# Moving two tail down-projection evacuations from Vector to Scalar and GpSimd, and reordering loop and tail work

A Trainium2 kernel in raw Bass, reviewed for correctness before it was run.

## The reference

~~~python
import numpy as np
import jax
import jax.numpy as jnp
def _softmax(x, axis=-1):
    return jax.nn.softmax(x, axis=axis)
def _gelu(x):
    return jax.nn.gelu(x, approximate=True)
def _silu(x):
    return jax.nn.silu(x)
def _sigmoid(x):
    return jax.nn.sigmoid(x)
def _layernorm(x, axis=-1, eps=1e-05):
    m = jnp.mean(x, axis=axis, keepdims=True)
    v = jnp.var(x, axis=axis, keepdims=True)
    return (x - m) / jnp.sqrt(v + eps)
def _scatter_add(tgt, idx, src, axis=0):
    return tgt.at[idx].add(src)
def _segment_sum(src, seg, n):
    return jax.ops.segment_sum(src, seg, n)
kernel_name = 'mk_decoder_postln_d1_seqx_r4_d3e54d'
def setup_inputs(seed: int=0):
    np.random.seed(seed)
    _w = jnp.asarray
    def _rec_inputs():
        import jax
        import jax.numpy as jnp
        _rk = jax.random.key(seed)
        x = 0.0001212 + 1 * jax.random.normal(jax.random.fold_in(_rk, 1), (8, 256, 512), jnp.float32)
        _lenS = 256 - jax.random.randint(jax.random.fold_in(_rk, 7), (8,), 0, max(1, 256 // 4) + 1, jnp.int32)
        _lenS2 = 256 - jax.random.randint(jax.random.fold_in(_rk, 8), (8,), 0, max(1, 256 // 4) + 1, jnp.int32)
        _ctx_2048P = jax.random.normal(jax.random.fold_in(_rk, 11), (8, 16, 512), jnp.float32)
        _ctx_2048c = jax.random.dirichlet(jax.random.fold_in(_rk, 511), 0.3 * jnp.ones((16,), jnp.float32), (8, 256))
        _ctx_2048t = jnp.einsum('bsk,bkd->bsd', _ctx_2048c, _ctx_2048P)
        _ctx_2048t = _ctx_2048t * jax.lax.rsqrt(jnp.mean(jnp.square(_ctx_2048t)) + 1e-12) * 0.953939
        ctx_2048 = 0.000173663 + 1.0001 * (_ctx_2048t + 0.3 * jax.random.normal(jax.random.fold_in(_rk, 611), (8, 256, 512), jnp.float32))
        return (x, ctx_2048)
    x, ctx_2048 = _rec_inputs()
    def _L0_attn_setup():
        import jax, jax.numpy as jnp
        import numpy as np
        EPS = 1e-05
        def _linear_scan(a, b):
            def combine(c1, c2):
                a1, b1 = c1
                a2, b2 = c2
                return (a2 * a1, a2 * b1 + b2)
            _, h = jax.lax.associative_scan(combine, (a, b), axis=1)
            return h
        key = jax.random.key(seed)
        ks = jax.random.split(key, 6)
        B, S, D = (4, 1024, 512)
        scale = 1.0 / np.sqrt(D)
        x = jax.random.normal(ks[0], (B, S, D), dtype=jnp.float32)
        Wi = jax.random.normal(ks[1], (D, D), dtype=jnp.float32) * scale
        Wf = jax.random.normal(ks[2], (D, D), dtype=jnp.float32) * scale
        Wg = jax.random.normal(ks[3], (D, D), dtype=jnp.float32) * scale
        w_norm = jnp.ones((D,), dtype=jnp.float32)
        Wo = jax.random.normal(ks[4], (D, D), dtype=jnp.float32) * scale
        return {'x': x, 'Wi': Wi, 'Wf': Wf, 'Wg': Wg, 'w_norm': w_norm, 'Wo': Wo}
    _L0_attn_all = _L0_attn_setup()
    _L0_attn_in = {k: v for k, v in _L0_attn_all.items() if k in ('Wi', 'Wf', 'Wg', 'w_norm', 'Wo')}
    del _L0_attn_all
    def _L0_xattn_setup():
        import jax, jax.numpy as jnp
        import numpy as np
        B_DIM, T_DIM, C_DIM = (16, 256, 512)
        def _wkv(w, u, k, v):
            Bn, Tn, Cn = k.shape
            NEG_INF = jnp.float32(-1e+38)
            def step(carry, kv_t):
                p, q, o = carry
                kt, vt = kv_t
                no = jnp.maximum(o, u + kt)
                A = jnp.exp(o - no)
                E = jnp.exp(u + kt - no)
                y = (A * p + E * vt) / (A * q + E)
                no2 = jnp.maximum(w + o, kt)
                A2 = jnp.exp(w + o - no2)
                E2 = jnp.exp(kt - no2)
                return ((A2 * p + E2 * vt, A2 * q + E2, no2), y)
            init = (jnp.zeros((Bn, Cn), k.dtype), jnp.zeros((Bn, Cn), k.dtype), jnp.full((Bn, Cn), NEG_INF, k.dtype))
            kT = jnp.moveaxis(k, 1, 0)
            vT = jnp.moveaxis(v, 1, 0)
            _, yT = jax.lax.scan(step, init, (kT, vT))
            return jnp.moveaxis(yT, 0, 1)
        key = jax.random.key(seed)
        k1, k2, k3, k4 = jax.random.split(key, 4)
        w = -jnp.exp(jax.random.normal(k1, (C_DIM,), jnp.float32))
        u = jax.random.normal(k2, (C_DIM,), jnp.float32)
        k = jax.random.normal(k3, (B_DIM, T_DIM, C_DIM), jnp.float32)
        v = jax.random.normal(k4, (B_DIM, T_DIM, C_DIM), jnp.float32)
        return {'B': B_DIM, 'T': T_DIM, 'C': C_DIM, 'w': w, 'u': u, 'k': k, 'v': v}
    _L0_xattn_all = _L0_xattn_setup()
    _L0_xattn_in = {k: v for k, v in _L0_xattn_all.items() if k in ('w', 'u')}
    del _L0_xattn_all
    def _L0_ffn_setup():
        import jax, jax.numpy as jnp
        import numpy as np
        QMAX = 127.0
        EPS = 1e-08
        def _quant_dequant(v, axis):
            scale = jnp.max(jnp.abs(v), axis=axis, keepdims=True) / QMAX
            scale = jnp.maximum(scale, EPS)
            q = jnp.clip(jnp.round(v / scale), -QMAX, QMAX)
            return q * scale
        def _ste(v, axis):
            return v + jax.lax.stop_gradient(_quant_dequant(v, axis) - v)
        key = jax.random.key(seed)
        k1, k2, k3 = jax.random.split(key, 3)
        H, I = (512, 1408)
        x = jax.random.normal(k1, (4, 512, H), dtype=jnp.float32)
        w_gate_up = jax.random.normal(k2, (2 * I, H), dtype=jnp.float32) * H ** (-0.5)
        w_down = jax.random.normal(k3, (H, I), dtype=jnp.float32) * I ** (-0.5)
        return {'x': x, 'w_gate_up': w_gate_up, 'w_down': w_down}
    _L0_ffn_all = _L0_ffn_setup()
    _L0_ffn_in = {k: v for k, v in _L0_ffn_all.items() if k in ('w_gate_up', 'w_down')}
    del _L0_ffn_all
    return {'x': x, 'ctx_2048': ctx_2048, 'L0_attn_Wi': _L0_attn_in['Wi'], 'L0_attn_Wf': _L0_attn_in['Wf'], 'L0_attn_Wg': _L0_attn_in['Wg'], 'L0_attn_w_norm': _L0_attn_in['w_norm'], 'L0_attn_Wo': _L0_attn_in['Wo'], 'L0_xattn_w': _L0_xattn_in['w'], 'L0_xattn_u': _L0_xattn_in['u'], 'L0_ffn_w_gate_up': _L0_ffn_in['w_gate_up'], 'L0_ffn_w_down': _L0_ffn_in['w_down']}
def reference(x, ctx_2048, L0_attn_Wi, L0_attn_Wf, L0_attn_Wg, L0_attn_w_norm, L0_attn_Wo, L0_xattn_w, L0_xattn_u, L0_ffn_w_gate_up, L0_ffn_w_down):
    import jax
    import jax.numpy as jnp
    def _L0_attn_ref(x, Wi, Wf, Wg, w_norm, Wo):
        import jax, jax.numpy as jnp
        import numpy as np
        EPS = 1e-05
        def _linear_scan(a, b):
            def combine(c1, c2):
                a1, b1 = c1
                a2, b2 = c2
                return (a2 * a1, a2 * b1 + b2)
            _, h = jax.lax.associative_scan(combine, (a, b), axis=1)
            return h
        i = jnp.einsum('bsd,ed->bse', x, Wi)
        f = jnp.einsum('bsd,ed->bse', x, Wf)
        g = jnp.einsum('bsd,ed->bse', x, Wg)
        logf = jax.nn.log_sigmoid(f)
        a = jnp.exp(logf)
        b = jax.nn.silu(i) * (1.0 - a)
        h = _linear_scan(a, b)
        xg = h * (g * jax.nn.sigmoid(g))
        var = jnp.mean(jnp.square(xg), axis=-1, keepdims=True)
        y = xg * jax.lax.rsqrt(var + EPS) * w_norm
        return jnp.einsum('bse,de->bsd', y, Wo)
    def _L0_xattn_ref(B, T, C, w, u, k, v):
        import jax, jax.numpy as jnp
        import numpy as np
        B_DIM, T_DIM, C_DIM = (16, 256, 512)
        def _wkv(w, u, k, v):
            Bn, Tn, Cn = k.shape
            NEG_INF = jnp.float32(-1e+38)
            def step(carry, kv_t):
                p, q, o = carry
                kt, vt = kv_t
                no = jnp.maximum(o, u + kt)
                A = jnp.exp(o - no)
                E = jnp.exp(u + kt - no)
                y = (A * p + E * vt) / (A * q + E)
                no2 = jnp.maximum(w + o, kt)
                A2 = jnp.exp(w + o - no2)
                E2 = jnp.exp(kt - no2)
                return ((A2 * p + E2 * vt, A2 * q + E2, no2), y)
            init = (jnp.zeros((Bn, Cn), k.dtype), jnp.zeros((Bn, Cn), k.dtype), jnp.full((Bn, Cn), NEG_INF, k.dtype))
            kT = jnp.moveaxis(k, 1, 0)
            vT = jnp.moveaxis(v, 1, 0)
            _, yT = jax.lax.scan(step, init, (kT, vT))
            return jnp.moveaxis(yT, 0, 1)
        return _wkv(w, u, k, v)
    def _L0_ffn_ref(x, w_gate_up, w_down):
        import jax, jax.numpy as jnp
        import numpy as np
        QMAX = 127.0
        EPS = 1e-08
        def _quant_dequant(v, axis):
            scale = jnp.max(jnp.abs(v), axis=axis, keepdims=True) / QMAX
            scale = jnp.maximum(scale, EPS)
            q = jnp.clip(jnp.round(v / scale), -QMAX, QMAX)
            return q * scale
        def _ste(v, axis):
            return v + jax.lax.stop_gradient(_quant_dequant(v, axis) - v)
        I = w_down.shape[1]
        xq = _ste(x, axis=-1)
        w1q = _ste(w_gate_up, axis=-1)
        gate_up = jnp.einsum('bsh,oh->bso', xq, w1q)
        gate, up = (gate_up[..., :I], gate_up[..., I:])
        h = jax.nn.silu(gate) * up
        hq = _ste(h, axis=-1)
        w2q = _ste(w_down, axis=-1)
        return jnp.einsum('bsi,oi->bso', hq, w2q)
    x = _layernorm(x + _L0_attn_ref(x, L0_attn_Wi, L0_attn_Wf, L0_attn_Wg, L0_attn_w_norm, L0_attn_Wo), axis=-1)
    x = _layernorm(x + _L0_xattn_ref(8, 256, 512, L0_xattn_w, L0_xattn_u, x, ctx_2048), axis=-1)
    x = _layernorm(x + _L0_ffn_ref(x, L0_ffn_w_gate_up, L0_ffn_w_down), axis=-1)
    return x
_drawn_inputs = setup_inputs
def setup_inputs(seed=0):
    import zlib
    import numpy as np
    out = dict(_drawn_inputs(seed))
    spreads = {'L0_attn_w_norm': (1.0, 0.2)}
    factors = {}
    for name, (base, spread) in spreads.items():
        noise = np.random.default_rng([zlib.crc32(name.encode()), seed]).standard_normal(out[name].shape)
        drawn = base * np.exp(spread * noise) if base else spread * noise
        out[name] = jnp.asarray(drawn.astype(out[name].dtype))
    for name, factor in factors.items():
        out[name] = (out[name] * factor).astype(out[name].dtype)
    return out
~~~

## The kernel before

This version passed the check below.

Parts that the change does not touch are left out, as marked.

~~~python
import concourse.bass as bass
from concourse import mybir
from contextlib import ExitStack
F32 = mybir.dt.float32
F32R = mybir.dt.float32r
F16 = mybir.dt.float16
BF16 = mybir.dt.bfloat16
ALU = mybir.AluOpType
ACT = mybir.ActivationFunctionType
AX = mybir.AxisListType
P = 128
BATCHES, T, D, I = 8, 256, 512, 1408
DB = D // P
TB = T // P
IB = I // P
TILES = BATCHES * TB
TAIL = TILES - 5
EPS = 1e-5
QMAX = 127.0
QEPS = 1e-8
HALF = 1536.0
ROUND = float(3 * 2 ** 22 + 0x6600)
CHUNKS = [(0, 512), (512, 512), (1024, I - 1024)]
NC = len(CHUNKS)
PARTS = [(0, (IB + 1) // 2), ((IB + 1) // 2, IB // 2)]
UP_LOADS = 2 * IB // 2
LOADS = UP_LOADS + DB
RING = 3
ROWS = 2 * IB + DB
LOAD_AT = [0, 1, 2, 3, 4, 5, 6, 7, UP_LOADS, UP_LOADS + 1, 8, 9, 10, UP_LOADS + 2, UP_LOADS + 3]
HOMES = [0, 1, 2, 0, 1, 2, 0, 1, RING, RING + 1, 2, 0, 1, 2, 1]
SPREADS = [(0, IB, 6), (IB, 2 * IB, LOADS - 2), (2 * IB, ROWS, LOADS)]
PROJ = 6
U_CAP, U_FREE = 72.0, 16.0
def decoder_layer(nc, xT, x, cT, wfT, wiT, wgT, w_norm, woT, w, u, w_gate_up, w_down, out,
                  scratch):
    ctx = ExitStack()
    with ctx:
        def sb(name, shape, dt=F32):
            return ctx.enter_context(nc.sbuf_tensor(name, shape, dt))
        def sem(name):
            return ctx.enter_context(nc.semaphore(name))
# ... lines 43 to 126 left out
        proj_ps = ctx.enter_context(nc.psum_tensor("proj_ps", [P, 2, 512], F32))
        turn_ps = ctx.enter_context(nc.psum_tensor("turn_ps", [P, 1024], F32))
        slot_ps = ctx.enter_context(nc.psum_tensor("slot_ps", [P, 2, 1024], F32))
# ... lines 130 to 163 left out
        def turned_hidden(n, t, part):
            if isinstance(n, int) and n >= TAIL:
                return proj_ps[:, part, 0:PARTS[part][1] * P // 2].bitcast(F16)
            return part_16((t + 1 + NC) % 2, part)
        def down_ps(n, t):
            if isinstance(n, int) and n > TAIL:
                return turn_ps[:, (1 - t) * 512:(1 - t) * 512 + D]
            return slot_ps[:, (t + NC) % 2, 0:D]
        def z3_of(n, t):
            if isinstance(n, int) and n >= TILES - 2:
                return x1[:, t, :]
# ... lines 175 to 185 left out
        OUT_PROJ = 3
# ... lines 187 to 274 left out
        mlp_done = sem("mlp_done")
        gate_scaled = sem("gate_scaled")
        mlp_read = sem("mlp_read")
        silu_ready = sem("silu_ready")
        hid_ready = sem("hid_ready")
        hid_max_ready = sem("hid_max_ready")
        hid_top_ready = sem("hid_top_ready")
        hid_scale_ready = sem("hid_scale_ready")
        hid_rec_ready = sem("hid_rec_ready")
        hid_inv_ready = sem("hid_inv_ready")
        hid_rounded = sem("hid_rounded")
        hq_turned = sem("hq_turned")
        hq_ready = sem("hq_ready")
        down_done = sem("down_done")
        down_read = sem("down_read")
        z3_ready = sem("z3_ready")
        stats3_ready = sem("stats3_ready")
        mv3_ready = sem("mv3_ready")
        ve3_ready = sem("ve3_ready")
        rstd3_ready = sem("rstd3_ready")
        neg_mean3_ready = sem("neg_mean3_ready")
        shift3_ready = sem("shift3_ready")
        y3_ready = sem("y3_ready")
        out_stored = [sem(f"out_stored{par}") for par in range(2)]
        block = ctx.enter_context(nc.Block())
        @block.sync
        def _(sp):
            def load_xT(b):
                wait(sp, h_ready, b)
                sp.dma_start(forget[:, :, :], xT[b]).then_inc(xT_loaded, 16)
            def load_x(b):
# ... lines 306 to 359 left out
            def store(n, b, par):
                sp.wait_ge(y3_ready, n + 1)
                sp.dma_start(out[b, par], z3_of(n, par)).then_inc(out_stored[par], 16)
            def iteration(b, more=True):
                store(b * TB - 2, b - 1, 0)
# ... lines 365 to 418 left out
            for par in range(2):
                sp.wait_ge(out_stored[par], 16 * BATCHES)
        @block.tensor
        def _(pe):
# ... lines 423 to 488 left out
            def turn_inputs(b):
# ... lines 490 to 496 left out
                last.then_inc(xq_turned, 1)
            def mlp_up(b, par, t, chunks=range(NC)):
                n = b * TB + t
                for c in chunks:
# ... lines 501 to 513 left out
                    elif c == 1:
# ... lines 515 to 518 left out
                        else:
                            wait(pe, down_read, n - 1)
                    else:
                        pe.wait_ge(mlp_read, n * NC + 1)
# ... lines 523 to 547 left out
            def mlp_down(n, t, parts=(0, 1)):
                if isinstance(n, int) and n > TAIL:
# ... lines 550 to 552 left out
                    if n > TAIL + 2:
                        pe.wait_ge(down_read, n - 1)
                elif parts[0] == 0:
                    pe.wait_ge(mlp_read, chunks_read(n))
                for part in parts:
                    first, count = PARTS[part]
                    pe.wait_ge(hq_ready, 2 * n + part + 1)
                    for i in range(first, first + count):
                        last = nc.tensor.matmul(down_ps(n, t), hqT[:, i, :], w2q[:, i, :],
                                                start=(i == 0), stop=(i == IB - 1))
                if parts[-1] == 1:
                    last.then_inc(down_done, 1)
            def turn_rows(q):
                pe.wait_ge(rows_rounded, q + 1)
# ... lines 567 to 593 left out
            def warm_up():
                for _ in range(40):
                    nc.tensor.transpose(proj_ps[:, 0, 0:P // 2].bitcast(F16), identity16[:, :],
                                        identity16[:, :])
            def keep_busy(count, spare=slot_ps[:, 0, 512:512 + P // 2]):
                for _ in range(count):
                    nc.tensor.transpose(spare.bitcast(F16), identity16[:, :], identity16[:, :])
            def iteration(b, par):
                n = b * TB
                mlp_up(b, par, 0, [0])
                mlp_up(b, par, 0, [1])
                turn_keys(b + 1, 0)
                turn_keys(b + 1, 1)
                mlp_up(b, par, 0, [2])
                project(b + 2, 0)
                project(b + 2, 1)
                project(b + 2, 2)
                turn_hidden(n - 1, 1, 0)
                turn_hidden(n - 1, 1, 1)
                project(b + 2, 3)
                mlp_down(n - 1, 1)
                project(b + 2, 4)
                project(b + 2, 5)
                mlp_up(b, par, 1, [0])
                mlp_up(b, par, 1, [1])
                mlp_up(b, par, 1, [2])
                turn_values(b + 1, 0)
                turn_values(b + 1, 1)
                turn_hidden(n, 0, 0)
                turn_hidden(n, 0, 1)
                project_out(b + 2, 0)
                sum_squares(b + 2)
                project_out(b + 2, 1)
                mlp_down(n, 0, (0,))
                turn_inputs(b + 1)
                mlp_down(n, 0, (1,))
            pe.wait_ge(identity_ready, 1)
            warm_up()
            warm_up()
# ... lines 633 to 674 left out
            turn_keys(1, 1)
            mlp_up(0, 0, 0, [0])
            turn_rows(13)
            project(2, 1)
# ... lines 679 to 743 left out
        def _(act):
            def read_projection(b, k):
# ... lines 746 to 754 left out
                if m == 0:
                    nc.scalar.activation(dst[:, e, :], src, ACT.Tanh, bias=zero_bias[:, :],
                                         scale=0.5).then_inc(proj_read, 1)
                else:
                    nc.scalar.activation(dst[:, e, :], src, ACT.Silu,
                                         bias=zero_bias[:, :]).then_inc(proj_read, 1)
            def forget_gate(b):
                act.wait_ge(proj_read, b * PROJ + 2)
                nc.scalar.activation(forget[:, :, :], forget[:, :, :], ACT.Identity,
                                     bias=gate_bias[:, :], scale=0.5).then_inc(forget_ready, 1)
            def split_x(b):
                act.wait_ge(xT_loaded, b * 16 + 16)
                wait(act, proj_done, b * PROJ)
                nc.scalar.activation(x_high[:, :, :], forget[:, :, :], ACT.Identity,
                                     bias=zero_bias[:, :]).then_inc(x_high_ready, 1)
            def split_states(b):
                act.wait_ge(xg_ready, b + 1)
                wait(act, wo_done, b * TB)
                nc.scalar.activation(xg_high[:, :, :], inp[:, :, :], ACT.Identity,
                                     bias=zero_bias[:, :]).then_inc(xg_high_ready, 1)
            def split_half(k):
                m, half = k
# ... lines 777 to 788 left out
            def square(b):
                act.wait_ge(xg_ready, b + 1)
                nc.scalar.activation(sq[:, :, :], inp[:, :, :], ACT.Square,
                                     bias=zero_bias[:, :]).then_inc(sq_ready, 1)
            def exponential(b, h):
                act.wait_ge(k_turned, 2 * b + h + 1)
# ... lines 795 to 798 left out
                for c in range(2 * h, 2 * h + 2):
                    last = nc.scalar.activation(num[:, c, :], turn_feat[:, c, :], ACT.Exp,
                                                bias=key_bias[:, c:c + 1])
                last.then_inc(e_copy_ready, 1)
                for c in range(2 * h, 2 * h + 2):
                    last = nc.scalar.activation(turn_feat[:, c, :], turn_feat[:, c, :], ACT.Exp,
                                                bias=key_bias[:, c:c + 1])
                last.then_inc(e_ready, 1)
            def logarithm(b, h):
                act.wait_ge(den_ready, 2 * b + h + 1)
                nc.scalar.activation(blocks(rec_copy, h), blocks(den, h), ACT.Ln,
                                     bias=zero_bias[:, :]).then_inc(ln_ready, 1)
            def reciprocal(b, h):
                act.wait_ge(ln_ready, 2 * b + h + 1)
                nc.scalar.activation(blocks(rec_copy, h), blocks(rec_copy, h), ACT.Exp,
                                     bias=zero_bias[:, :], scale=-1.0).then_inc(rec_copy_ready, 1)
            def place_reciprocal(b, h):
                act.wait_ge(rec_copy_ready, 2 * b + h + 1)
                act.wait_ge(num_ready, 2 * b + h + 1)
                nc.scalar.activation(blocks(turn_feat, h), blocks(rec_copy, h), ACT.Identity,
                                     bias=zero_bias[:, :]).then_inc(rec_ready, 1)
            def normalise_1(b):
                act.wait_ge(shift1_ready, b + 1)
# ... lines 822 to 825 left out
                for t in range(TB):
                    nc.scalar.activation(x1[:, t, :], z1[:, t, :], ACT.Identity,
                                         bias=shift1[:, t:t + 1],
                                         scale=rstd1[:, t:t + 1]).then_inc(x1_ready, 1)
            def normalise_3(n, t):
                act.wait_ge(shift3_ready, n + 1)
                nc.scalar.activation(z3_of(n, t), z3_of(n, t), ACT.Identity,
                                     bias=shift3[:, t:t + 1],
                                     scale=rstd3[:, t:t + 1]).then_inc(y3_ready, 1)
            def round_2(b, par, t):
                act.wait_ge(x2_inv_ready, b + 1)
                nc.scalar.activation(z2[:, t, :], x2[par][:, t, :], ACT.Identity,
                                     bias=round_bias[:, :],
                                     scale=x2_inv[:, t:t + 1]).then_inc(x2_rounded, 1)
            def read_inputs(b, par):
                act.wait_ge(xq_turned, b + 1)
                wait(act, mlp_done, (b - 1) * TB * NC)
                nc.scalar.activation(xqT[:, par, :, :], turn_16, ACT.Identity,
                                     bias=half_bias[:, :]).then_inc(xq_ready, 1)
            def silu(b, par, t, chunks=range(NC)):
                n = b * TB + t
                for c in chunks:
                    at, width = CHUNKS[c]
                    act.wait_ge(gate_scaled, n * NC + c + 1)
                    g = gate_buf[:, at:at + width]
                    nc.scalar.activation(g, g, ACT.Silu, bias=zero_bias[:, :],
                                         scale=x2_scale[:, par, t:t + 1]).then_inc(silu_ready, 1)
            def round_hidden(n, t, part):
                act.wait_ge(hid_inv_ready, n + 1)
                first, count = PARTS[part]
                h = hid_buf(t)[:, first * P:(first + count) * P]
                nc.scalar.activation(h, h, ACT.Identity, bias=round_bias[:, :],
                                     scale=hid_inv[:, t:t + 1]).then_inc(hid_rounded, 1)
            def read_hidden(n, t, part):
                act.wait_ge(hq_turned, 2 * n + part + 1)
                wait(act, down_done, n)
                first, count = PARTS[part]
                nc.scalar.activation(
                    hqT[:, first:first + count, :].rearrange("p i t -> p (i t)"),
                    turned_hidden(n, t, part), ACT.Identity,
                    bias=half_bias[:, :]).then_inc(hq_ready, 1)
            def keep_rows(q):
                act.wait_ge(rows_turned, q + 1)
                load = LOAD_AT[q]
                if load < UP_LOADS:
                    dst, n = w1q[:, :, 2 * load * P:(2 * load + 2) * P], 2 * D
                    src = slot_16(row_slot(q), n).rearrange("p (d o) -> p d o", d=DB)
                else:
                    o = (load - UP_LOADS) * P
                    dst = w2q[:, :, o:o + P]
                    src = slot_16(row_slot(q), I).rearrange("p (i o) -> p i o", i=IB)
                nc.scalar.activation(dst, src, ACT.Identity,
                                     bias=half_bias[:, :]).then_inc(rows_kept, 1)
            def read_scales(k):
                first, end, _ = SPREADS[k]
                act.wait_ge(scales_turned, k + 1)
                nc.scalar.activation(scale_out[0:end - first, k, :], scales_ps(k), ACT.Identity,
                                     bias=zero_bias[0:end - first, :],
                                     scale=1.0 / QMAX if k == 1 else 1.0
                                     ).then_inc(scales_read, 1)
            def decay():
                act.wait_ge(cols_loaded, 48)
                act.wait_ge(biases_ready, 2)
                nc.scalar.activation(decay_col[:, :], w_col[:, :], ACT.Exp,
                                     bias=zero_bias[:, :])
                nc.scalar.activation(bonus_col[:, :], u_cap[:, :], ACT.Exp,
                                     bias=zero_bias[:, :]).then_inc(decay_col_ready, 1)
            def exp_tables():
                nc.scalar.preload_act_table_set("natural_log_exp_and_others")
            def silu_tables():
                nc.scalar.preload_act_table_set("silu_and_others")
            def iteration(b, par):
                n = b * TB
                split_x(b + 2)
                normalise_1(b + 1)
                if not isinstance(n, int) or n > TB:
                    normalise_3(n - 3, 1)
                exp_tables()
                exponential(b + 1, 0)
                exponential(b + 1, 1)
                silu_tables()
                silu(b, par, 0, [0])
                read_projection(b + 2, 0)
                silu(b, par, 0, [1])
                round_hidden(n - 1, 1, 0)
                round_hidden(n - 1, 1, 1)
                read_projection(b + 2, 1)
                silu(b, par, 0, [2])
                normalise_3(n - 2, 0)
                read_projection(b + 2, 2)
                forget_gate(b + 2)
                read_hidden(n - 1, 1, 0)
                read_hidden(n - 1, 1, 1)
                read_projection(b + 2, 3)
                exp_tables()
                logarithm(b + 1, 0)
                logarithm(b + 1, 1)
                reciprocal(b + 1, 0)
                place_reciprocal(b + 1, 0)
                reciprocal(b + 1, 1)
                place_reciprocal(b + 1, 1)
                silu_tables()
                read_projection(b + 2, 4)
                read_projection(b + 2, 5)
                round_hidden(n, 0, 0)
                round_hidden(n, 0, 1)
                silu(b, par, 1, [0])
                split_states(b + 2)
                square(b + 2)
                silu(b, par, 1, [1])
                read_hidden(n, 0, 0)
                read_hidden(n, 0, 1)
                silu(b, par, 1, [2])
                round_2(b + 1, 1 - par, 0)
                round_2(b + 1, 1 - par, 1)
                read_inputs(b + 1, 1 - par)
            silu_tables()
            act.wait_ge(consts_ready, 1)
            split_half((0, 0))
            split_x(0)
            split_half((0, 1))
# ... lines 947 to 1030 left out
            square(2)
            round_hidden(0, 0, 0)
            round_hidden(0, 0, 1)
            silu(0, 0, 1, [0])
            silu(0, 0, 1, [1])
# ... lines 1036 to 1045 left out
            normalise_1(7)
            round_hidden(11, 1, 0)
            round_hidden(11, 1, 1)
            normalise_3(9, 1)
            silu(6, 0, 0, [0])
            silu(6, 0, 0, [1])
            read_hidden(11, 1, 0)
            silu(6, 0, 0, [2])
            exp_tables()
            exponential(7, 0)
            exponential(7, 1)
            read_hidden(11, 1, 1)
            logarithm(7, 0)
            reciprocal(7, 0)
            logarithm(7, 1)
            reciprocal(7, 1)
            silu_tables()
            silu(6, 0, 1, [0])
            place_reciprocal(7, 0)
            place_reciprocal(7, 1)
            round_hidden(12, 0, 0)
            read_hidden(12, 0, 0)
            silu(6, 0, 1, [1])
            round_hidden(12, 0, 1)
            silu(6, 0, 1, [2])
            read_hidden(12, 0, 1)
            normalise_3(10, 0)
            round_2(7, 1, 0)
            round_2(7, 1, 1)
            read_inputs(7, 1)
            normalise_3(11, 1)
            round_hidden(13, 1, 0)
            silu(7, 1, 0, [0])
            read_hidden(13, 1, 0)
            silu(7, 1, 0, [1])
            round_hidden(13, 1, 1)
            silu(7, 1, 0, [2])
            normalise_3(12, 0)
            read_hidden(13, 1, 1)
            silu(7, 1, 1, [0])
            round_hidden(14, 0, 0)
            silu(7, 1, 1, [1])
            silu(7, 1, 1, [2])
            round_hidden(14, 0, 1)
            read_hidden(14, 0, 0)
            read_hidden(14, 0, 1)
            round_hidden(15, 1, 0)
            round_hidden(15, 1, 1)
            read_hidden(15, 1, 0)
            read_hidden(15, 1, 1)
            normalise_3(13, 1)
        @block.gpsimd
        def _(pool):
            def split_x(b):
                pool.wait_ge(x_high_ready, b + 1)
                nc.gpsimd.tensor_tensor(x_low[:, :, :], forget[:, :, :],
                                        x_high[:, :, :].bitcast(F32),
                                        ALU.subtract).then_inc(x_low_ready, 1)
            def round_rows(q):
                pool.wait_ge(row_inv_ready, q + 1)
                rows, cols = load_rows_of(q)
                for a in range(cols.stop - cols.start):
# ... lines 1108 to 1152 left out
                wait(pool, x2_ready, b * TB)
                nc.gpsimd.tensor_tensor(ve2[:, :], mv2[:, :, 1], eps_col[:, :],
                                        ALU.add).then_inc(ve2_ready, 1)
                pool.wait_ge(ve2_ready, b + 1)
                nc.gpsimd.tensor_tensor(rstd2[:, :], ve2[:, :], minus_half[:, :],
                                        ALU.pow).then_inc(rstd2_ready, 1)
            def hidden(b, t, chunks=range(NC)):
                n = b * TB + t
                for c in chunks:
                    at, width = CHUNKS[c]
                    pool.wait_ge(silu_ready, n * NC + c + 1)
                    pool.wait_ge(mlp_read, n * NC + c + 1)
                    hid = hid_buf(t)[:, at:at + width]
                    nc.gpsimd.tensor_tensor(hid, hid, gate_buf[:, at:at + width],
                                            ALU.mult).then_inc(hid_ready, 1)
            def residual_3(n, par, t):
                pool.wait_ge(down_read, n + 1)
                nc.gpsimd.tensor_tensor(z3_of(n, t), z3_of(n, t), x2[par][:, t, :],
                                        ALU.add).then_inc(z3_ready, 1)
            def rstd_3(n, t):
                pool.wait_ge(mv3_ready, n + 1)
                wait(pool, y3_ready, n - 1)
                nc.gpsimd.tensor_tensor(ve3[:, t:t + 1], mv3[:, t, 1:2], eps_col[:, 0:1],
                                        ALU.add).then_inc(ve3_ready, 1)
                nc.gpsimd.tensor_tensor(neg_mean3[:, t:t + 1], mv3[:, t, 0:1],
                                        minus_ones[:, 0:1],
                                        ALU.mult).then_inc(neg_mean3_ready, 1)
                pool.wait_ge(ve3_ready, n + 1)
                nc.gpsimd.tensor_tensor(rstd3[:, t:t + 1], ve3[:, t:t + 1], minus_half[:, 0:1],
                                        ALU.pow).then_inc(rstd3_ready, 1)
                pool.wait_ge(neg_mean3_ready, n + 1)
# ... lines 1184 to 1221 left out
            nc.gpsimd.memset(q_state[:, :, 0], 0.0)
            nc.gpsimd.memset(zero_bias[:, :], 0.0).then_inc(consts_ready, 1)
            nc.gpsimd.memset(identity[:, :], 0.0).then_inc(identity_zeroed, 1)
            nc.gpsimd.wait_ge(identity_zeroed, 1)
# ... lines 1226 to 1273 left out
            rstd_1(2)
            iteration(1, 1)
            with pool.Fori(2, BATCHES - 2, 2) as b:
                iteration(b, 0)
                iteration(b + 1, 1)
            residual_3(10, 1, 0)
            hidden(6, 0, [0])
            hidden(6, 0, [1])
            hidden(6, 0, [2])
            rstd_3(10, 0)
            past_values(7, 0)
            past_values(7, 1)
            newton(7, 0)
            newton(7, 1)
            first_token(7)
            residual_3(11, 1, 1)
            hidden(6, 1, [0])
            hidden(6, 1, [1])
            rstd_2(7)
            pool.wait_ge(x2_ready, TILES)
            hidden(6, 1, [2])
            rstd_3(11, 1)
            residual_3(12, 0, 0)
            rstd_3(12, 0)
            hidden(7, 0, [0])
            hidden(7, 0, [1])
            hidden(7, 0, [2])
            hidden(7, 1, [0])
            hidden(7, 1, [1])
            hidden(7, 1, [2])
            residual_3(13, 0, 1)
            rstd_3(13, 1)
            rstd_last(14, 0)
            rstd_last(15, 1)
        @block.vector
        def _(dve):
            def split_half(k):
                m, half = k
                dve.wait_ge(half_high, 2 * m + half + 1)
                if m == OUT_PROJ:
                    for j in range(2):
                        e = 2 * half + j
                        last = nc.vector.scalar_tensor_tensor(
                            wo_low[:, e, :], staging[k][:, j, :], w_norm_col[:, e:e + 1],
                            wo_high[:, e, :].bitcast(F32), ALU.mult, ALU.subtract)
                    last.then_inc(wo_low_ready, 1)
# ... lines 1320 to 1444 left out
            def scale_2(b, par):
# ... lines 1446 to 1454 left out
                nc.vector.reciprocal(x2_inv[:, :], x2_scale[:, par, :]).then_inc(x2_inv_ready, 1)
            def scale_products(b, t, chunks=range(NC)):
                n = b * TB + t
                for c in chunks:
# ... lines 1459 to 1499 left out
            def hidden_scale(b, par, t):
                n = b * TB + t
                dve.wait_ge(hid_top_ready, n + 1)
                wait(dve, down_read, n - 1)
                nc.vector.tensor_scalar(hid_scale[:, t:t + 1], hid_top[:, :],
                                        x2_scale[:, par, t:t + 1], QEPS,
                                        ALU.mult, ALU.max).then_inc(hid_scale_ready, 1)
                dve.wait_ge(hid_scale_ready, n + 1)
                nc.vector.reciprocal(hid_rec[:, :], hid_scale[:, t:t + 1]).then_inc(hid_rec_ready, 1)
                dve.wait_ge(hid_rec_ready, n + 1)
                wait(dve, hid_rounded, 2 * n - 2)
                nc.vector.tensor_scalar(hid_inv[:, t:t + 1], hid_rec[:, :],
                                        x2_scale[:, par, t:t + 1], QMAX,
                                        ALU.mult, ALU.mult).then_inc(hid_inv_ready, 1)
            def read_down(n, b, t):
                if isinstance(n, int) and n == 0:
                    dve.wait_ge(scales_spread[2], 16)
                dve.wait_ge(down_done, n + 1)
                if not isinstance(n, int) or n <= TAIL:
                    wait(dve, out_stored[t], b * 16)
                nc.vector.scalar_tensor_tensor(z3_of(n, t), down_ps(n, t),
                                               hid_scale[:, t:t + 1], scale_rows[:, 2 * I:],
                                               ALU.mult, ALU.mult).then_inc(down_read, 1)
            def layer_norm_3(n, t):
                dve.wait_ge(z3_ready, n + 1)
                wait(dve, shift3_ready, n - 1)
                nc.vector.bn_stats(stats3[:, :], z3_of(n, t)).then_inc(stats3_ready, 1)
                wait_apart(dve, stats3_ready, n + 1)
                nc.vector.bn_aggr(mv3[:, t, :], stats3[:, :]).then_inc(mv3_ready, 1)
            def residual_last(n, t):
                dve.wait_ge(down_read, n + 1)
                nc.vector.tensor_tensor(z3_of(n, t), z3_of(n, t), x2[1][:, t, :],
                                        ALU.add).then_inc(z3_ready, 1)
            def layer_norm_last(n, t):
                dve.wait_ge(z3_ready, n + 1)
                nc.vector.bn_stats(stats3[:, :], z3_of(n, t)).then_inc(stats3_ready, 1)
                wait_apart(dve, stats3_ready, n + 1)
                dve.wait_ge(shift3_ready, TILES - 2)
# ... lines 1538 to 1541 left out
            def normalise_last(n, t):
                dve.wait_ge(rstd3_ready, n + 1)
                dve.wait_ge(y3_ready, n)
                nc.vector.tensor_scalar(z3_of(n, t), z3_of(n, t), mv3[:, t, 0:1],
                                        rstd3[:, t:t + 1], ALU.subtract,
                                        ALU.mult).then_inc(y3_ready, 1)
            def weigh_rows(q):
                dve.wait_ge(row_loaded[HOMES[q]], 16 * HOMES[:q + 1].count(HOMES[q]))
                rows, cols = load_rows_of(q)
                nc.vector.tensor_reduce(row_max[:, cols], rows, AX.X, ALU.max,
# ... lines 1552 to 1567 left out
            def iteration(b, par):
                n = b * TB
                hidden_max_row(b - 1, 1)
                hidden_scale(b - 1, 1 - par, 1)
                scale_products(b, 0, [0])
                scale_products(b, 0, [1])
                scale_products(b, 0, [2])
                sum_weights(b + 1, 0)
                layer_norm_3(n - 2, 0)
                denominator(b + 1, 0)
                sum_weights(b + 1, 1)
                denominator(b + 1, 1)
                place_decay(b + 1)
                sum_values(b + 1, 0)
                sum_values(b + 1, 1)
                numerator(b + 1, 0)
                numerator(b + 1, 1)
                hidden_max_row(b, 0)
                hidden_scale(b, par, 0)
                weigh_inputs(b + 2)
                recurrence(b + 2)
                read_down(n - 1, b - 1, 1)
                divide(b + 1, 0)
                divide(b + 1, 1)
                refine(b + 1, 0)
                refine(b + 1, 1)
                layer_norm_3(n - 1, 1)
                gating(b + 2)
                scale_products(b, 1, [0])
                scale_products(b, 1, [1])
                split_states(b + 2)
                residual_2(b + 1, 0)
                residual_2(b + 1, 1)
                layer_norm_2(b + 1)
                scale_products(b, 1, [2])
                normalise_2(b + 1, 1 - par)
                mean_square(b + 2)
                scale_2(b + 1, 1 - par)
                residual_1(b + 2, 0)
                residual_1(b + 2, 1)
                layer_norm_1(b + 2)
                read_down(n, b, 0)
            split_half((0, 0))
            split_first_x()
# ... lines 1612 to 1669 left out
            denominator(1, 0)
            scale_products(0, 0, [0])
            sum_weights(1, 1)
            denominator(1, 1)
            place_decay(1)
            scale_products(0, 0, [1])
            sum_values(1, 0)
            numerator(1, 0)
# ... lines 1678 to 1680 left out
            recurrence(2)
            scale_products(0, 0, [2])
            divide(1, 0)
            divide(1, 1)
# ... lines 1685 to 1693 left out
            normalise_2(1, 1)
            scale_products(0, 1, [0])
            scale_products(0, 1, [1])
            scale_2(1, 1)
            mean_square(2)
            scale_products(0, 1, [2])
            residual_1(2, 0)
            residual_1(2, 1)
            layer_norm_1(2)
            read_down(0, 0, 0)
            iteration(1, 1)
            with dve.Fori(2, BATCHES - 2, 2) as b:
# ... lines 1706 to 1708 left out
            hidden_scale(5, 1, 1)
            scale_products(6, 0, [0])
            scale_products(6, 0, [1])
            scale_products(6, 0, [2])
            layer_norm_3(10, 0)
            scale_products(6, 1, [0])
            hidden_max_row(6, 0)
            hidden_scale(6, 0, 0)
            sum_weights(7, 0)
            denominator(7, 0)
            sum_weights(7, 1)
            denominator(7, 1)
            place_decay(7)
            sum_values(7, 0)
            numerator(7, 0)
            sum_values(7, 1)
            numerator(7, 1)
            read_down(11, 5, 1)
            divide(7, 0)
            refine(7, 0)
            divide(7, 1)
            refine(7, 1)
            scale_products(6, 1, [1])
            residual_2(7, 0)
            residual_2(7, 1)
            layer_norm_2(7)
            scale_products(6, 1, [2])
            normalise_2(7, 1)
            scale_2(7, 1)
            layer_norm_3(11, 1)
            read_down(12, 6, 0)
            hidden_max_row(6, 1)
            hidden_scale(6, 0, 1)
            layer_norm_3(12, 0)
            scale_products(7, 0, [0])
            scale_products(7, 0, [1])
            hidden_max(7, 0, 0)
            scale_products(7, 0, [2])
            hidden_max(7, 0, 1)
            scale_products(7, 1, [0])
            hidden_max(7, 0, 2)
            hidden_max_last(7, 0)
            hidden_scale(7, 1, 0)
            scale_products(7, 1, [1])
            scale_products(7, 1, [2])
            hidden_max(7, 1, 0)
            read_down(13, 6, 1)
            hidden_max(7, 1, 1)
            hidden_max(7, 1, 2)
            hidden_max_last(7, 1)
            hidden_scale(7, 1, 1)
            layer_norm_3(13, 1)
            read_down(14, 7, 0)
            residual_last(14, 0)
            layer_norm_last(14, 0)
            read_down(15, 7, 1)
            residual_last(15, 1)
            layer_norm_last(15, 1)
            normalise_last(14, 0)
            normalise_last(15, 1)
def kernel(**inputs):
    import numpy as np
    import concourse.bacc as bacc
    from concourse.bass_utils import run_bass_kernel_spmd
    def feature_major(a):
        return np.ascontiguousarray(
            np.asarray(a).reshape(BATCHES, T, DB, P).transpose(0, 3, 2, 1))
    def token_major(a):
        return np.ascontiguousarray(
            np.asarray(a).reshape(BATCHES, TB, P, D).transpose(0, 2, 1, 3))
# ... lines 1779 to 1800 left out
    args = [nc.dram_tensor(f"{name}_dram", a.shape, mybir.dt.from_np(a.dtype),
                           kind="ExternalInput").ap() for name, a in arrays.items()]
    out = nc.dram_tensor("out_dram", (BATCHES, TB, P, D), F32, kind="ExternalOutput").ap()
    scratch = nc.dram_tensor("scratch_dram", (1, ROWS * P), F32, kind="Internal").ap()
# ... lines 1805 to 1808 left out
~~~

## The change

The change takes load off the Vector engine near the end of the kernel. For tiles 11 and 13, Scalar copies the down-projection out of PSUM with the per-row scale (`copy_down`), and GpSimd applies the per-column scale (`scale_down`) and signals `down_read` in place of `read_down`. In the steady loop, the second tile's first MLP chunk is issued and evacuated earlier, and two Scalar steps move so that the hidden-row rounding finishes sooner. In the tail, tile 14's evacuation and residual run before tile 13's layer norm, so that Vector need not idle while GpSimd finishes tile 13.

~~~diff
--- before.py
+++ after.py
@@ -286,8 +286,9 @@
         hq_turned = sem("hq_turned")
         hq_ready = sem("hq_ready")
         down_done = sem("down_done")
         down_read = sem("down_read")
+        down_copied = sem("down_copied")
         z3_ready = sem("z3_ready")
         stats3_ready = sem("stats3_ready")
         mv3_ready = sem("mv3_ready")
         ve3_ready = sem("ve3_ready")
@@ -611,11 +612,11 @@
                 turn_hidden(n - 1, 1, 0)
                 turn_hidden(n - 1, 1, 1)
                 project(b + 2, 3)
                 mlp_down(n - 1, 1)
+                mlp_up(b, par, 1, [0])
                 project(b + 2, 4)
                 project(b + 2, 5)
-                mlp_up(b, par, 1, [0])
                 mlp_up(b, par, 1, [1])
                 mlp_up(b, par, 1, [2])
                 turn_values(b + 1, 0)
                 turn_values(b + 1, 1)
@@ -855,8 +856,16 @@
                 first, count = PARTS[part]
                 h = hid_buf(t)[:, first * P:(first + count) * P]
                 nc.scalar.activation(h, h, ACT.Identity, bias=round_bias[:, :],
                                      scale=hid_inv[:, t:t + 1]).then_inc(hid_rounded, 1)
+            def copy_down(n, t):
+                act.wait_ge(down_done, n + 1)
+                act.wait_ge(hid_scale_ready, n + 1)
+                if n <= TAIL:
+                    act.wait_ge(out_stored[t], (n // TB) * 16)
+                nc.scalar.activation(z3_of(n, t), down_ps(n, t), ACT.Identity,
+                                     bias=zero_bias[:, :],
+                                     scale=hid_scale[:, t:t + 1]).then_inc(down_copied, 1)
             def read_hidden(n, t, part):
                 act.wait_ge(hq_turned, 2 * n + part + 1)
                 wait(act, down_done, n)
                 first, count = PARTS[part]
@@ -910,26 +919,26 @@
                 round_hidden(n - 1, 1, 0)
                 round_hidden(n - 1, 1, 1)
                 read_projection(b + 2, 1)
                 silu(b, par, 0, [2])
-                normalise_3(n - 2, 0)
                 read_projection(b + 2, 2)
                 forget_gate(b + 2)
                 read_hidden(n - 1, 1, 0)
                 read_hidden(n - 1, 1, 1)
+                normalise_3(n - 2, 0)
                 read_projection(b + 2, 3)
                 exp_tables()
                 logarithm(b + 1, 0)
                 logarithm(b + 1, 1)
                 reciprocal(b + 1, 0)
                 place_reciprocal(b + 1, 0)
                 reciprocal(b + 1, 1)
                 place_reciprocal(b + 1, 1)
+                round_hidden(n, 0, 0)
+                round_hidden(n, 0, 1)
                 silu_tables()
                 read_projection(b + 2, 4)
                 read_projection(b + 2, 5)
-                round_hidden(n, 0, 0)
-                round_hidden(n, 0, 1)
                 silu(b, par, 1, [0])
                 split_states(b + 2)
                 square(b + 2)
                 silu(b, par, 1, [1])
@@ -1061,8 +1070,9 @@
             reciprocal(7, 1)
             silu_tables()
             silu(6, 0, 1, [0])
             place_reciprocal(7, 0)
+            copy_down(11, 1)
             place_reciprocal(7, 1)
             round_hidden(12, 0, 0)
             read_hidden(12, 0, 0)
             silu(6, 0, 1, [1])
@@ -1088,8 +1098,9 @@
             silu(7, 1, 1, [2])
             round_hidden(14, 0, 1)
             read_hidden(14, 0, 0)
             read_hidden(14, 0, 1)
+            copy_down(13, 1)
             round_hidden(15, 1, 0)
             round_hidden(15, 1, 1)
             read_hidden(15, 1, 0)
             read_hidden(15, 1, 1)
@@ -1164,8 +1175,12 @@
                     pool.wait_ge(mlp_read, n * NC + c + 1)
                     hid = hid_buf(t)[:, at:at + width]
                     nc.gpsimd.tensor_tensor(hid, hid, gate_buf[:, at:at + width],
                                             ALU.mult).then_inc(hid_ready, 1)
+            def scale_down(n, t, count):
+                pool.wait_ge(down_copied, count)
+                nc.gpsimd.tensor_tensor(z3_of(n, t), z3_of(n, t), scale_rows[:, 2 * I:],
+                                        ALU.mult).then_inc(down_read, 1)
             def residual_3(n, par, t):
                 pool.wait_ge(down_read, n + 1)
                 nc.gpsimd.tensor_tensor(z3_of(n, t), z3_of(n, t), x2[par][:, t, :],
                                         ALU.add).then_inc(z3_ready, 1)
@@ -1285,8 +1300,9 @@
             past_values(7, 1)
             newton(7, 0)
             newton(7, 1)
             first_token(7)
+            scale_down(11, 1, 1)
             residual_3(11, 1, 1)
             hidden(6, 1, [0])
             hidden(6, 1, [1])
             rstd_2(7)
@@ -1300,8 +1316,9 @@
             hidden(7, 0, [2])
             hidden(7, 1, [0])
             hidden(7, 1, [1])
             hidden(7, 1, [2])
+            scale_down(13, 1, 2)
             residual_3(13, 0, 1)
             rstd_3(13, 1)
             rstd_last(14, 0)
             rstd_last(15, 1)
@@ -1586,15 +1603,15 @@
                 hidden_scale(b, par, 0)
                 weigh_inputs(b + 2)
                 recurrence(b + 2)
                 read_down(n - 1, b - 1, 1)
+                scale_products(b, 1, [0])
                 divide(b + 1, 0)
                 divide(b + 1, 1)
                 refine(b + 1, 0)
                 refine(b + 1, 1)
                 layer_norm_3(n - 1, 1)
                 gating(b + 2)
-                scale_products(b, 1, [0])
                 scale_products(b, 1, [1])
                 split_states(b + 2)
                 residual_2(b + 1, 0)
                 residual_2(b + 1, 1)
@@ -1722,9 +1739,8 @@
             sum_values(7, 0)
             numerator(7, 0)
             sum_values(7, 1)
             numerator(7, 1)
-            read_down(11, 5, 1)
             divide(7, 0)
             refine(7, 0)
             divide(7, 1)
             refine(7, 1)
@@ -1751,16 +1767,15 @@
             hidden_scale(7, 1, 0)
             scale_products(7, 1, [1])
             scale_products(7, 1, [2])
             hidden_max(7, 1, 0)
-            read_down(13, 6, 1)
             hidden_max(7, 1, 1)
             hidden_max(7, 1, 2)
             hidden_max_last(7, 1)
             hidden_scale(7, 1, 1)
-            layer_norm_3(13, 1)
             read_down(14, 7, 0)
             residual_last(14, 0)
+            layer_norm_3(13, 1)
             layer_norm_last(14, 0)
             read_down(15, 7, 1)
             residual_last(15, 1)
             layer_norm_last(15, 1)
~~~

## The check

The check is the build for the chip, then a run in the instruction-level simulator with its race detector on. The run must end, and the outputs must be finite and agree with the reference within bounds. The ways it can end:

A. it passes
B. a data race: two accesses to the same memory (SBUF, PSUM or DRAM) that nothing orders, a PSUM bank conflict among them
C. a semaphore race: a wait that different increments can meet, or an increment or clear that is not ordered with a wait and can change what the wait sees
D. deadlock or hang: instructions wait on each other for ever, whether the build finds the cycle, the simulator stops, or the run times out
E. NaN or inf turns up in an output or on the way
F. wrong values: finite, but they differ from the reference by more than the check allows
G. a read of memory that was never written or still holds another tile's data, or an access out of bounds
H. the build refuses the kernel: no space, an operand or instruction that the hardware rules do not allow, or a check of the builder such as low-precision accumulation
I. the chip stops the program with an error

## The review, before the run

The largest risk is that `down_read` and `z3_ready` now take increments from Vector and GpSimd in new interleavings. Both are shared counters, so a wait for fewer than all the increments is sound only if it is settled which increments can meet it.

**`down_read`.** Vector raises it for tiles 10, 12, 14 and 15, GpSimd for 11 and 13.
- 10 before 11: GpSimd runs `residual_3(10, 1, 0)`, which waits for 11, before `scale_down(11, 1, 1)`.
- 11 before 12: Vector runs `layer_norm_3(11, 1)` before `read_down(12, 6, 0)`. It waits for `z3_ready` 12, which follows `scale_down(11)` on GpSimd.
- 12 before 13: `residual_3(12, 0, 0)` waits for 13 before `scale_down(13, 1, 2)`.
- 13 before 14: `hidden_scale(7, 1, 1)` has `wait(dve, down_read, n - 1)`, that is 14, before `read_down(14, 7, 0)`.

This counter is totally ordered. The `hid_scale` column and the `turn_ps` half reused by tile 15 are therefore protected.

**`z3_ready`.** GpSimd raises it in `residual_3` up to tile 13, which is increment 14. Vector raises it in `residual_last` for tiles 14 and 15.
- Before the change, Vector ran `layer_norm_3(13, 1)`, with its wait for 14, ahead of `residual_last(14, 0)`. GpSimd's increment had to be in before Vector added its own.
- Now Vector runs `read_down(14, 7, 0)`, `residual_last(14, 0)`, `layer_norm_3(13, 1)`.
- Vector knows only `down_read` >= 14, so `scale_down(13)` is done. GpSimd's next instruction, `residual_3(13, 0, 1)`, is a 512-column add that may still be running.
- `residual_last` waits for `down_read` 15, which Vector itself supplies. `read_down(14)` waits for `down_done` 15, and PE's `mlp_down(14)` needs `hq_ready` 30 and `down_read` 13. Nothing shown on that path waits for tile 13's residual.
- From 13, `z3_ready` can reach 14 through `residual_last(14)` alone. The wait `dve.wait_ge(z3_ready, n + 1)` with n = 13 then passes, and `bn_stats` may read tile 13's `z3` while GpSimd is still adding `x2`.
- The other wait in `layer_norm_3(13)`, `shift3_ready` >= 12, does not help. `layer_norm_last(14)` waits for 15, but it comes afterwards.

One wait can thus be met by either of two unordered increments. The data race on `z3_of(13, 1)` is its consequence.

**`copy_down`.** It waits for `down_done` and `hid_scale_ready`. For tile 11 it also waits for `out_stored[1]` >= 5*16 = 80, the same value that `read_down(11, 5, 1)` used. `down_copied` has one producer and counts 1 and 2, matching the two `scale_down` calls.

**PSUM.** Tile 11 is read from `slot_ps[:, 0, 0:512]`, and PE's chunk 1 of tile 13 waits for `down_read` 12. Tile 13 is in `turn_ps[:, 0:512]`, and `mlp_down(15)` waits for 14. The default `keep_busy` target starts at column 512, which is another bank. GpSimd touches only SBUF.

**Deadlock.** `copy_down(11)` needs PE and earlier Scalar work, not `place_reciprocal(7, 1)`. `copy_down(13)` needs tile 15's up-projection, which PE issues before `mlp_down(13, 1)`, but not `hidden_scale(7, 1, 1)`. `rstd_3(13)` waits for `mv3_ready` 14, which Vector reaches without help from it. No cycle found.

**Loop reorder.** PE's second-tile chunk 0 goes to slot 1, already drained through `hq_ready` by `mlp_down(n - 1, 1)`. Vector's `scale_products(b, 1, [0])` follows `hidden_max_row(b, 0)`, so `gate_buf` is free. The later `normalise_3` still precedes its `y3_ready` consumers. `round_hidden` uses Identity, which is filler in every activation set (the Trainium skill, "ScalarE: Activation LUTs").

**`scale_rows` on GpSimd.** It was loaded before `read_down(0)`, and GpSimd has long since waited on `down_read`.

**Numerics.** The two multiplications are the same.

Least trusted place: `layer_norm_3(13, 1)` placed after `residual_last(14, 0)`.

A 8%, B 13%, C 71%, D 3%, E 0.5%, F 2%, G 1%, H 1%, I 0.5%

Forecast: C.

## The result

The version failed with a semaphore race.

~~~text
SemaphoreRace: DVE (I-5391) waits for semaphore $212 z3_ready >= 14, which can be met by Pool (I-4193) (incremented it to 14) and also by DVE (I-5389) (incremented it to 15): on hardware the wait may pass after either.
~~~

## The repair

A later version passed the same check. Against the failing version:

~~~diff
--- before.py
+++ after.py
@@ -1093,19 +1093,18 @@
             normalise_3(12, 0)
             read_hidden(13, 1, 1)
             silu(7, 1, 1, [0])
             round_hidden(14, 0, 0)
             silu(7, 1, 1, [1])
             silu(7, 1, 1, [2])
             round_hidden(14, 0, 1)
             read_hidden(14, 0, 0)
             read_hidden(14, 0, 1)
-            copy_down(13, 1)
             round_hidden(15, 1, 0)
             round_hidden(15, 1, 1)
             read_hidden(15, 1, 0)
             read_hidden(15, 1, 1)
             normalise_3(13, 1)
         @block.gpsimd
         def _(pool):
             def split_x(b):
                 pool.wait_ge(x_high_ready, b + 1)
@@ -1311,19 +1310,18 @@
             rstd_3(11, 1)
             residual_3(12, 0, 0)
             rstd_3(12, 0)
             hidden(7, 0, [0])
             hidden(7, 0, [1])
             hidden(7, 0, [2])
             hidden(7, 1, [0])
             hidden(7, 1, [1])
             hidden(7, 1, [2])
-            scale_down(13, 1, 2)
             residual_3(13, 0, 1)
             rstd_3(13, 1)
             rstd_last(14, 0)
             rstd_last(15, 1)
         @block.vector
         def _(dve):
             def split_half(k):
                 m, half = k
                 dve.wait_ge(half_high, 2 * m + half + 1)
@@ -1762,25 +1760,26 @@
             scale_products(7, 0, [2])
             hidden_max(7, 0, 1)
             scale_products(7, 1, [0])
             hidden_max(7, 0, 2)
             hidden_max_last(7, 0)
             hidden_scale(7, 1, 0)
             scale_products(7, 1, [1])
             scale_products(7, 1, [2])
             hidden_max(7, 1, 0)
+            read_down(13, 6, 1)
             hidden_max(7, 1, 1)
             hidden_max(7, 1, 2)
             hidden_max_last(7, 1)
             hidden_scale(7, 1, 1)
+            layer_norm_3(13, 1)
             read_down(14, 7, 0)
             residual_last(14, 0)
-            layer_norm_3(13, 1)
             layer_norm_last(14, 0)
             read_down(15, 7, 1)
             residual_last(15, 1)
             layer_norm_last(15, 1)
             normalise_last(14, 0)
             normalise_last(15, 1)
 def kernel(**inputs):
     import numpy as np
     import concourse.bacc as bacc
~~~

## Which parts matter

Each of these was run through the same check:

- only the part of the repair at lines 1102 to 1102 (from `copy_down(13, 1)`) of the failing version: deadlocked ("DeadlockException: Deadlock detected! / simulate(): machine quiescent with 11 timeline(s) still parked — deadlock: /   core 0 I-189: parked on SemWait { wait: SyncWait { sync_type: semaphore, id: 219, ant_name: Some("y3_ready"), wait_mode: sem_ge_imm, wait_value: Some(14), wait_reg: None }, receive_overhead_ns: 0 }")
- only the part of the repair at lines 1320 to 1320 (from `scale_down(13, 1, 2)`) of the failing version: deadlocked ("DeadlockException: Deadlock detected! / simulate(): machine quiescent with 10 timeline(s) still parked — deadlock: /   core 0 I-189: parked on SemWait { wait: SyncWait { sync_type: semaphore, id: 219, ant_name: Some("y3_ready"), wait_mode: sem_ge_imm, wait_value: Some(14), wait_reg: None }, receive_overhead_ns: 0 }")
- only the part of the repair at lines 1771 to 1771 (from `hidden_max(7, 1, 1)`) of the failing version: failed with a data race ("PsumBankConflict: PSUM bank conflict (core 0): Activation READ(turn_ps) and the earlier DVE READ(turn_ps) both use PSUM bank 2, partitions 0-31, and nothing orders them: the earlier instruction is DVE instruction #618 and engine Activation is only synchronized with DVE instructions through #615. Two engines may not access one 2048-byte PSUM bank within the same 32-partition quadrant at the same time, reads included and whether or not their bytes overlap (here partitions 0-127 on DVE and 0-127 on Activation): the bank is one single-ported RAM per partitio")
- only the part of the repair at lines 1775 to 1777 (from `read_down(14, 7, 0)`) of the failing version: passed the check

## Why

`z3_ready` is one counter with two producers in the tail. GpSimd raises it in `residual_3` up to tile 13, whose increment is the fourteenth. Vector raises it in `residual_last` for tiles 14 and 15.

The failing version has this order on Vector: `read_down(14, 7, 0)`, `residual_last(14, 0)`, `layer_norm_3(13, 1)`. The last of these begins with `dve.wait_ge(z3_ready, n + 1)`, and n = 13 makes that a wait for 14. This is the wait in the message, `z3_ready >= 14`.

By then Vector has itself issued the increment of `residual_last(14, 0)`. Nothing places it after GpSimd's increment of tile 13:

- `hidden_scale(7, 1, 1)` holds Vector until `down_read` is 14, so `scale_down(13, 1, 2)` is complete.
- GpSimd's next call, `residual_3(13, 0, 1)`, may still be running.
- `read_down(14, 7, 0)` and `residual_last(14, 0)` wait on `down_done` and `down_read`, neither of which waits for that add.

With the counter at 13, either increment can take it to 14. In the simulated order GpSimd made it 14 and Vector made it 15, as the tool prints. The opposite order is equally allowed. Then the wait passes on Vector's own increment, and `bn_stats` may read tile 13's sum before GpSimd has finished it.

Before the change `layer_norm_3(13, 1)` came ahead of `read_down(14, 7, 0)`. Vector had made no increment of `z3_ready` yet, so 14 could come from GpSimd alone.

The repair's hunk at lines 1775 to 1777 restores that order, and run alone it passed. It is a cure, not a silencing. When Vector waits for 14, every possible increment is GpSimd's, and passing the wait proves tile 13's add complete. It also orders Vector's later increments after GpSimd's last one.

The other three parts return tile 13's evacuation to Vector and have nothing to do with the race. The passing run still has `copy_down(13, 1)` and `scale_down(13, 1, 2)`. Taken singly, each of the three breaks a handover that needs all its pieces:

- Without `copy_down(13, 1)`, `down_copied` stops at 1. GpSimd parks at `scale_down(13, 1, 2)`, which waits for 2 and stands before `residual_3(13, 0, 1)`. So `down_read` stays at 13.
- Without `scale_down(13, 1, 2)`, `down_read` also stays at 13. GpSimd parks at `residual_3(13, 0, 1)`, which waits for 14.
- In both cases Vector parks at `hidden_scale(7, 1, 1)`, which waits for `down_read` 14 and stands before `read_down(14, 7, 0)`. The missing increment has no other source, so `y3_ready` never reaches the 14 in the message.
- With `read_down(13, 6, 1)` back while `copy_down(13, 1)` remains, Vector and Scalar both read tile 13 from `turn_ps`. Nothing orders the two reads, hence the bank conflict.

The passing run also clears the offload of tile 11, the loop reorder and the moved Scalar steps, since all of them remain in it.

The evidence does not settle how often Vector's increment would come first. Nor does it show why the later version also gave up tile 13's offload. A separate semaphore for Vector's residuals, keeping tile 14 ahead of tile 13's norm, might serve as well (not run).

## On a chip

It can do harm. The Trainium skill, "Trainium Architecture — The Big Picture", says the engines run in parallel and synchronise only through semaphores, so if `residual_last(14, 0)` increments before GpSimd finishes tile 13's add, `bn_stats` may take its statistics from a half-added row and tile 13 comes out finite but wrong. That order is allowed by the code; no run shown has it, and how likely it is on a chip is not shown.

## The review in hindsight

The review named the fault, its place and the letter. The deciding step was to list the producers of `z3_ready` apart from those of `down_read`, and then ask what Vector knows when it reaches the moved `layer_norm_3(13, 1)`. It found only `down_read` >= 14, which proves `scale_down(13)` done but not `residual_3(13, 0, 1)`. It concluded that "`z3_ready` can reach 14 through `residual_last(14)` alone", which is the second source in the tool's message.

It also put the stale read of `z3_of(13, 1)` in its proper place, as a consequence of the ambiguous wait, and chose C over B accordingly.

Its clearances of `down_read`, `down_copied`, the PSUM banks, the loop reorder and deadlock agree with the run of lines 1775 to 1777 alone, which kept all of those and passed. No real flaw appears in the argument on `z3_ready`.

## What to carry to other kernels

When a change moves a wait past an increment of the same semaphore on the waiting engine, count again who can supply the awaited value. For each other producer of a shared counter, check whether its increment is ordered after the wait or before the increment the wait is meant for; if it is neither, the threshold may not tell the producers apart. Check each counter separately: here `down_read` stayed ordered across two engines while `z3_ready`, one instruction further on, did not. When an evacuation moves between engines, move its producer, its consumer and the old call together, since each piece of this repair's handover run alone deadlocked or raced.
